# A change to a kernel

A Trainium2 kernel in raw Bass. Each change is traced through the code before it is run; then its result is given, and at the end why.

## The inputs

The reference program's inputs, by name, type and shape:

~~~text
L0_attn_x: float32 [1, 2048, 128]
L0_attn_Wk: float32 [128, 128]
L0_attn_bk: float32 [128]
L0_attn_Wv: float32 [128, 128]
L0_attn_bv: float32 [128]
L0_attn_ln_g: float32 [128]
L0_attn_ln_b: float32 [128]
L0_attn_Wo: float32 [128, 128]
L0_attn_bo: float32 [128]
L0_ffn_Wqkv: float32 [6, 128, 3072]
L0_ffn_q_scale: float32 [6, 64]
L0_ffn_k_scale: float32 [6, 64]
L0_ffn_Wo: float32 [6, 1024, 128]
L0_ffn_ln_g: float32 [6, 128]
L0_ffn_ln_b: float32 [6, 128]
L0_ffn_W1: float32 [6, 128, 682]
L0_ffn_b1: float32 [6, 682]
L0_ffn_W2: float32 [6, 341, 128]
L0_ffn_b2: float32 [6, 128]
L0_c: float32 [1, 128]
L0_wmod: float32 [128, 768]
~~~

## The kernel

This version passes the check below.

~~~python
import numpy as np
import concourse.bass as bass
from concourse import mybir
from contextlib import ExitStack
F32 = mybir.dt.float32
BF16 = mybir.dt.bfloat16
I32 = mybir.dt.int32
ALU = mybir.AluOpType
ACT = mybir.ActivationFunctionType
AX = mybir.AxisListType.X
N, D = 2048, 128
P = 128
NT = N // P
LAYERS, H, DH, W = 6, 16, 64, 32
HP = H // 2
NW = P // W
INNER = H * DH
DI = 341
CH = 512
NC_ = N // CH
NQ = N * D // (P * 4)
KT = [128, 128, DI - 256]
LN_EPS = 1e-5
NORM_GUARD = 1e-24
MASKED = -1e30
RSQRT_MAGIC = 0x5F3759DF
C_ID, C_TRI, C_ONE, C_AVG, C_CEN, C_MASK, C_MASK0 = 0, 128, 256, 384, 512, 640, 704
C_KS, C_RSQ, C_EPS, C_END = 768, 769, 785, 786
R_BKV, R_G, R_B, R_BO, R_END = 0, 256, 384, 512, 640
L_G, L_B, L_B2, L_BA, L_BG, L_END = 0, 1, 2, 3, 6, 9
GATE_BANK, A_BANK = [0, 1, 2], [3, 4, 5]
QK_BANK = [0, 1, 6, 7]
AD_SILU, AD_MOD, AD_XC1, AD_H, AD_KV, AD_PRE, AD_XC2, AD_N, AD_XC3, AD_H2, C_OUT = 4, 18, 21, 37, 40, 97, 129, 145, 152, 168, 170
AA_EXPC, AA_SQ1, AA_HT, AA_KSQ, AA_MEM, AA_SQ2, AA_NT, AA_SQ3, A_XT = range(1, 10)
A_MOD, A_T1, A_KV, A_CUM, A_T2, A_WO, A_T3, C_T = range(1, 9)
FREE = 1
NEWTON = 3
NORM_LINKS = 1 + 2 + 3 * NEWTON
PERM = [[0, 1, 2, 3], [1, 0, 3, 2], [2, 3, 0, 1], [3, 2, 1, 0]]
SIGN = [[1, 1, 1, 1], [-1, 1, -1, 1], [-1, 1, 1, -1], [-1, -1, 1, 1]]
def program(nc, x_d, cst_d, row_d, c_d, wmod_d, wkv_d, woa_d, tab_d, scl_d, wqkv_d, wo_d, w1_d, w2_d, prm_d,
            out_d):
    ctx = ExitStack()
    with ctx:
        def sb(name, shape, dt=F32):
            return ctx.enter_context(nc.sbuf_tensor(name, shape, dt))
        def sem(name):
            return ctx.enter_context(nc.semaphore(name))
        cst = sb("cst", [P, C_END])
        row = sb("row", [P, R_END])
        maskb = sb("maskb", [P, 2, 8, 2 * W], BF16)
        identb = sb("identb", [P, P], BF16)
        mod = sb("mod", [P, 6 * D])
        x1 = sb("x1", [P, NT, D])
        xT = sb("xT", [P, 1 + N])
        wbuf = sb("wbuf", [P, 3 * INNER])
        wo = sb("wo", [P, HP, D])
        w1 = sb("w1", [P, 2 * DI])
        w2 = sb("w2", [P, 3, D])
        prm = sb("prm", [P, LAYERS, L_END])
        pl = sb("pl", [P, L_END])
        scl = sb("scl", [P, LAYERS, 4 * DH])
        tab = sb("tab", [P, NT, 4 * DH])
        tabl = sb("tabl", [P, NT, 4 * DH])
        xs = sb("xs", [P, P])
        sq = sb("sq", [P, 2 * INNER])
        tr = sb("tr", [P, 4, 2, 512])
        t1, t2 = (tr[:, 2 * j:2 * j + 2, :, :].rearrange("p a b n -> p (a b n)") for j in range(2))
        u = sb("u", [P, 2 * INNER])
        ss = sb("ss", [P, 2 * H])
        rn = sb("rn", [P, 2 * H])
        ra = sb("ra", [P, 2 * H])
        vs = sb("vs", [P, 2, HP * DH])
        vf = sb("vf", [P, 2, NW, HP * DH])
        qT = sb("qT", [P, HP, P])
        kT = sb("kT", [P, 2, HP, W + P])
        pr = sb("pr", [P, H, 2 * W])
        mx = sb("mx", [P, H])
        rs = sb("rs", [P, H])
        ri = sb("ri", [P, H])
        pT = sb("pT", [P, HP, P])
        od = sb("od", [P, 2 * INNER])
        o = od[:, 0:INNER]
        oT = od[:, INNER:2 * INNER].rearrange("p (k n) -> p k n", n=P)
        st = sb("st", [P, 512])
        st2 = sb("st2", [P, 512])
        st3 = sb("st3", [P, 512])
        tok = lambda b: b[:, 0:N].rearrange("p (t d) -> p t d", d=D)
        h_keep = od[:, :]
        pre = xT[:, 1:1 + N].rearrange("p (t d) -> p t d", d=D)
        ps = ctx.enter_context(nc.psum_tensor("ps", [P, 8, 512], F32))
        v_scr = nc.dram_tensor("v_scratch", [W + N, 2 * HP * DH], F32, kind="Internal").ap()
        in_x, in_cst, in_vec, in_wa = sem("in_x"), sem("in_cst"), sem("in_vec"), sem("in_wa")
        in_tab, in_prm, zero_row = sem("in_tab"), sem("in_prm"), sem("zero_row")
        in_wqkv, in_wo, in_w12 = sem("in_wqkv"), sem("in_wo"), sem("in_w12")
        cleared, tabs_ready, masks_ready = sem("cleared"), sem("tabs_ready"), sem("masks_ready")
        a_dve, a_act, a_pe = sem("a_dve"), sem("a_act"), sem("a_pe")
        xs_ready, proj_done, v_evac = sem("xs_ready"), sem("proj_done"), sem("v_evac")
        v_stored, v_frames = sem("v_stored"), sem("v_frames")
        squared, rotated, added, sq_summed, link = sem("squared"), sem("rotated"), sem("added"), sem("sq_summed"), sem("link")
        q_normed, k_normed, q_trans, k_trans = sem("q_normed"), sem("k_normed"), sem("q_trans"), sem("k_trans")
        q_evac, k_evac, k_carried = sem("q_evac"), sem("k_evac"), sem("k_carried")
        scored, max_ready, shifted, exp_done = sem("scored"), sem("max_ready"), sem("shifted"), sem("exp_done")
        sum_ready, rsum_ready = sem("sum_ready"), sem("rsum_ready")
        p_trans, p_evac, av_done, o_normed = sem("p_trans"), sem("p_evac"), sem("av_done"), sem("o_normed")
        o_trans, o_evac, y_done, x_added = sem("o_trans"), sem("o_evac"), sem("y_done"), sem("x_added")
        f_xs, f_cen, f_sq, f_var, f_cp = sem("f_xs"), sem("f_cen"), sem("f_sq"), sem("f_var"), sem("f_cp")
        f_std, f_rstd, f_xn, f_aff, f_prm = sem("f_std"), sem("f_rstd"), sem("f_xn"), sem("f_aff"), sem("f_prm")
        f_gate, f_a, f_gelu, f_ag, f_y, f_x = sem("f_gate"), sem("f_a"), sem("f_gelu"), sem("f_ag"), sem("f_y"), sem("f_x")
        out_done = sem("out_done")
        ident = cst[:, C_ID:C_ID + P]
        block = ctx.enter_context(nc.Block())
        fxs = sq[:, 0:N].rearrange("p (c n) -> p c n", n=CH)
        fsq = t1[:, 0:N].rearrange("p (c n) -> p c n", n=CH)
        fxc = t2[:, 0:N].rearrange("p (c n) -> p c n", n=CH)
        fg = u[:, 0:3 * CH].rearrange("p (k n) -> p k n", n=CH)
        avg = cst[:, C_AVG:C_AVG + P]
        cen = cst[:, C_CEN:C_CEN + P]
        @block.sync
        def _(sp):
            for s in (v_evac, k_normed, v_frames, av_done, y_done, proj_done, k_trans, scored, rotated, v_stored, sq_summed,
                      f_ag, f_y, shifted, x_added, o_normed, added, p_trans, o_trans, f_x):
                sp.sem_inc(s, FREE)
            sp.dma_start(x1[:, :, :], x_d.rearrange("(t p) d -> p t d", p=P)).then_inc(in_x, 16)
            sp.dma_start(cst[:, :], cst_d).then_inc(in_cst, 16)
            sp.dma_start(st[:, 0:1], c_d).then_inc(in_vec, 16)
            sp.dma_start(wo[:, 0:6, :], wmod_d.rearrange("p (a d) -> p a d", d=D)).then_inc(in_vec, 16)
            sp.dma_start(row[:, :], row_d.partition_broadcast(P)).then_inc(in_vec, 16)
            sp.dma_start(w1[:, 0:256], wkv_d).then_inc(in_wa, 16)
            sp.dma_start(w1[:, 256:384], woa_d).then_inc(in_wa, 16)
            sp.dma_start(scl[:, :, :], scl_d.partition_broadcast(P)).then_inc(in_tab, 16)
            sp.dma_start(tab[:, :, :], tab_d.rearrange("(t p) c -> p t c", p=P)).then_inc(in_tab, 16)
            sp.dma_start(prm[:, :, :], prm_d).then_inc(in_prm, 16)
            sp.wait_ge(cleared, 1)
            sp.dma_start(v_scr[0:W, :], vf[0:W, 0, 0:2, :].rearrange("p w n -> p (w n)")).then_inc(zero_row, 16)
            sp.wait_ge(zero_row, 16)
            sp.wait_ge(a_pe, A_MOD)
            with sp.Fori(0, LAYERS) as L:
                rows, n_proj, n_y, n_xs = (sp.snap(x) for x in (L * P, L * (6 * NT) + FREE, L * NT + FREE, L * (2 * NT) + 2))
                sp.wait_ge(proj_done, n_proj)
                sp.dma_start(wbuf[:, :], wqkv_d[bass.ds(rows, P), :]).then_inc(in_wqkv, 16)
                sp.wait_ge(y_done, n_y)
                sp.dma_start(wo[:, :, :], wo_d[bass.ds(rows, P), :].rearrange("p (k d) -> p k d", d=D)).then_inc(in_wo, 16)
                sp.wait_ge(xs_ready, n_xs)
                sp.dma_start(w1[:, :], w1_d[bass.ds(rows, P), :]).then_inc(in_w12, 16)
                sp.dma_start(w2[:, :, :], w2_d[bass.ds(rows, P), :].rearrange("p (k d) -> p k d", d=D)).then_inc(in_w12, 16)
                with sp.Fori(0, NT) as t:
                    g = L * NT + t
                    even, odd, n_v, n_fr, n_st, n_av = (sp.snap(x) for x in (t * P, t * P + W, g * 2 + 2 + FREE, g * 64 + FREE, g * 16 + 16 + FREE, g + FREE))
                    sp.wait_ge(v_frames, n_fr)
                    sp.wait_ge(v_evac, n_v)
                    sp.dma_start(v_scr[bass.ds(odd, P), :], vs[:, :, :].rearrange("p a n -> p (a n)")).then_inc(v_stored, 16)
                    sp.wait_ge(av_done, n_av)
                    sp.wait_ge(v_stored, n_st)
                    for a in range(2):
                        for w, first in enumerate((even, odd)):
                            src = v_scr[bass.ds(first, P), a * HP * DH:(a + 1) * HP * DH]
                            sp.dma_start(vf[DH * a:DH * a + DH, a, w:NW:2, :],
                                         src.rearrange("(w p) n -> p w n", p=2 * W)).then_inc(v_frames, 16)
            sp.wait_ge(a_dve, C_OUT)
            sp.dma_start(out_d.rearrange("(t p) d -> p t d", p=P), x1[:, :, :]).then_inc(out_done, 16)
            sp.wait_ge(out_done, 16)
            sp.wait_ge(v_stored, LAYERS * NT * 16 + FREE)
            sp.wait_ge(v_frames, LAYERS * NT * 64 + FREE)
        @block.gpsimd
        def _(pool):
            pool.memset(vf[:, :, :, :], 0.0).then_inc(cleared, 1)
            pool.memset(kT[:, :, :, :], 0.0).then_inc(cleared, 1)
            pool.memset(xT[:, 0:1], 0.0).then_inc(cleared, 1)
            pool.wait_ge(in_cst, 16)
            pool.tensor_copy(identb[:, :], ident).then_inc(masks_ready, 1)
            for m, c in enumerate((C_MASK, C_MASK0)):
                pool.tensor_copy(maskb[:, m, :, :], cst[:, c:c + 2 * W].unsqueeze(1).broadcast_to([P, 8, 2 * W])).then_inc(masks_ready, 1)
            def finish_qk(g):
                pool.wait_ge(k_trans, g * 2 + FREE)
                uh = u[:, :].rearrange("p (j c h d) -> p j c h d", j=2, c=2, d=DH)
                th = tr[:, :, :, :].rearrange("p (j c) s (h d) -> p j c s h d", j=2, d=DH)
                for j in range(2):
                    pool.wait_ge(rotated, g * 4 + 2 * j + 2 + FREE)
                    for x in range(2):
                        lo, hi = slice(32 * x, 32 * x + 32), slice(32 - 32 * x, 64 - 32 * x)
                        pool.tensor_tensor(uh[:, j, :, :, lo], th[:, j, :, 0, :, lo], th[:, j, :, 1, :, hi], ALU.add).then_inc(added, 1)
                pool.wait_ge(link, g * NORM_LINKS + NORM_LINKS)
                for j, done in enumerate((q_normed, k_normed)):
                    pool.wait_ge(added, g * 4 + 2 * j + 2 + FREE)
                    x = u[:, j * INNER:(j + 1) * INNER].rearrange("p (h d) -> p h d", d=DH)
                    pool.tensor_tensor(x, x, rn[:, j * H:(j + 1) * H].unsqueeze(2).broadcast_to([P, H, DH]), ALU.mult).then_inc(done, 1)
            pool.wait_ge(in_tab, 32)
            with pool.Fori(0, LAYERS) as L:
                pool.wait_ge(rotated, L * (4 * NT) + FREE)
                pool.tensor_tensor(tabl[:, :, :], tab[:, :, :],
                                   scl[:, bass.ds(L, 1), :].broadcast_to([P, NT, 4 * DH]), ALU.mult).then_inc(tabs_ready, 1)
                finish_qk(L * NT)
                finish_qk(L * NT + 1)
                with pool.Fori(0, NT - 2) as t:
                    finish_qk(L * NT + t + 2)
        @block.scalar
        def _(act):
            step = [0]
            def did(ins, sem_=a_act):
                step[0] += 1
                ins.then_inc(sem_, 1)
                return step[0]
            act.wait_ge(in_vec, 48)
            assert did(act.activation(st[:, 1:2], st[:, 0:1], ACT.Exp, scale=-1.0)) == AA_EXPC
            act.wait_ge(a_dve, AD_XC1)
            assert did(act.activation(tok(t2), tok(t1), ACT.Square)) == AA_SQ1
            act.wait_ge(a_pe, A_T1)
            assert did(act.activation(u[:, 0:N], ps[:, 0:4, :].rearrange("p b n -> p (b n)"), ACT.Copy)) == AA_HT
            act.wait_ge(a_dve, AD_KV)
            assert did(act.activation(sq[:, 0:N], t1[:, 0:N], ACT.Square)) == AA_KSQ
            act.wait_ge(a_pe, A_CUM)
            assert did(act.activation(t2[:, 0:N], ps[:, 0:4, :].rearrange("p b n -> p (b n)"), ACT.Copy)) == AA_MEM
            act.wait_ge(a_dve, AD_XC2)
            assert did(act.activation(tok(t2), tok(u), ACT.Square)) == AA_SQ2
            act.wait_ge(a_pe, A_T2)
            assert did(act.activation(t1[:, 0:N], ps[:, 4:8, :].rearrange("p b n -> p (b n)"), ACT.Copy)) == AA_NT
            act.wait_ge(a_dve, AD_XC3)
            assert did(act.activation(tok(t2), tok(t1), ACT.Square)) == AA_SQ3
            act.wait_ge(a_pe, A_T3)
            act.wait_ge(cleared, 3)
            assert did(act.activation(xT[:, 1:1 + N], ps[:, 4:8, :].rearrange("p b n -> p (b n)"), ACT.Copy)) == A_XT
            def evac_v(g):
                act.wait_ge(v_stored, g * 16 + FREE)
                for a in range(2):
                    act.wait_ge(proj_done, g * 6 + a + 5 + FREE)
                    act.activation(vs[:, a, :], ps[:, a, :], ACT.Copy).then_inc(v_evac, 1)
            def squares(g, chunks):
                act.wait_ge(sq_summed, g + FREE)
                for c in chunks:
                    act.wait_ge(proj_done, g * 6 + c + 1 + FREE)
                    act.activation(sq[:, c * 512:c * 512 + 512], ps[:, QK_BANK[c], :], ACT.Square).then_inc(squared, 1)
            def probabilities(g):
                act.wait_ge(shifted, g + 1 + FREE)
                act.activation(pr[:, :, :], pr[:, :, :], ACT.Exp, scale=8.0).then_inc(exp_done, 1)
            def evac_p(g):
                act.wait_ge(av_done, g + FREE)
                for b in range(2):
                    act.wait_ge(p_trans, g * 2 + b + 1 + FREE)
                    act.activation(pT[:, 4 * b:4 * b + 4, :], bank(2 + b), ACT.Copy).then_inc(p_evac, 1)
            def evac_qk(g):
                act.wait_ge(scored, g + FREE)
                act.activation(kT[:, :, :, 0:W], kT[:, :, :, P:P + W], ACT.Copy, scale=cst[:, C_KS:C_KS + 1]).then_inc(k_carried, 1)
                for b in range(2):
                    act.wait_ge(q_trans, g * 2 + b + 1)
                    act.activation(qT[:, 4 * b:4 * b + 4, :], bank(2 + b), ACT.Copy).then_inc(q_evac, 1)
                act.wait_ge(k_carried, g + 1)
                for b in range(2):
                    act.wait_ge(k_trans, g * 2 + b + 1 + FREE)
                    for a in range(2):
                        r = slice(DH * a, DH * a + DH)
                        act.activation(kT[r, a, 4 * b:4 * b + 4, W:W + P], bank(2 + b)[r], ACT.Copy).then_inc(k_evac, 1)
            def evac_o(g):
                act.wait_ge(y_done, g + FREE)
                for b in range(2):
                    act.wait_ge(o_trans, g * 2 + b + 1 + FREE)
                    act.activation(oT[:, 4 * b:4 * b + 4, :], bank(2 + b), ACT.Copy).then_inc(o_evac, 1)
            def bank(b):
                return ps[:, b, :].rearrange("p (a n) -> p a n", n=P)
            with act.Fori(0, LAYERS) as L:
                for t in range(2):
                    squares(L * NT + t, range(4))
                    evac_v(L * NT + t)
                evac_qk(L * NT)
                with act.Fori(0, NT - 2) as t:
                    g = L * NT + t
                    squares(g + 2, (0, 1))
                    probabilities(g)
                    squares(g + 2, (2, 3))
                    evac_v(g + 2)
                    evac_p(g)
                    evac_qk(g + 1)
                    evac_o(g)
                for t in (NT - 2, NT - 1):
                    g = L * NT + t
                    probabilities(g)
                    evac_p(g)
                    if t < NT - 1:
                        evac_qk(g + 1)
                    evac_o(g)
                def square(c):
                    act.wait_ge(f_cen, L * NC_ + c + 1)
                    act.activation(fsq[:, c, :], ps[:, c % 2, :], ACT.Square).then_inc(f_sq, 1)
                def deviation(c):
                    act.wait_ge(f_var, L * NC_ + c + 1)
                    act.activation(fsq[:, c, :], ps[:, 2 + c % 2, :], ACT.Sqrt, bias=cst[:, C_EPS:C_EPS + 1]).then_inc(f_std, 1)
                square(0)
                for c in range(NC_):
                    if c + 1 < NC_:
                        square(c + 1)
                    deviation(c)
                for c in range(NC_):
                    act.wait_ge(f_ag, L * (3 * NC_) + 3 * c + FREE)
                    act.wait_ge(f_y, L * NC_ + c + FREE)
                    for k in range(3):
                        act.wait_ge(f_gate, L * (3 * NC_) + 3 * c + k + 1)
                        act.activation(fg[0:KT[k], k, :], ps[0:KT[k], GATE_BANK[k], :], ACT.Gelu,
                                       bias=pl[0:KT[k], L_BG + k:L_BG + k + 1]).then_inc(f_gelu, 1)
        @block.tensor
        def _(pe):
            step = [0]
            def did(ins):
                step[0] += 1
                ins.then_inc(a_pe, 1)
                return step[0]
            def tile(b, t):
                return ps[:, b + t // 4, (t % 4) * P:(t % 4) * P + P]
            pe.wait_ge(a_dve, AD_SILU)
            for j in range(2):
                mm = pe.matmul(ps[:, 6 + j, 0:384], st2[:, 0:P], wo[:, 3 * j:3 * j + 3, :], start=True, stop=True)
            assert did(mm) == A_MOD
            pe.wait_ge(a_dve, AD_H)
            for t in range(NT):
                mm = pe.transpose(tile(0, t), tok(sq)[:, t, :], ident)
            assert did(mm) == A_T1
            pe.wait_ge(a_act, AA_HT)
            pe.wait_ge(a_dve, AD_MOD)
            pe.wait_ge(in_wa, 32)
            for t in range(NT):
                mm = pe.matmul(ps[:, t // 2, (t % 2) * 256:(t % 2) * 256 + 256], u[:, t * P:t * P + P], w1[:, 0:256], start=True, stop=True)
            assert did(mm) == A_KV
            pe.wait_ge(a_dve, AD_PRE)
            for t in range(NT):
                mm = pe.matmul(tile(0, t), cst[:, C_TRI:C_TRI + P], tok(u)[:, t, :], start=True, stop=(t == 0))
                if t:
                    mm = pe.matmul(tile(0, t), cst[:, C_ONE:C_ONE + P], pre[:, t, :], start=False, stop=True)
            assert did(mm) == A_CUM
            pe.wait_ge(a_dve, AD_N)
            for t in range(NT):
                mm = pe.transpose(tile(4, t), tok(u)[:, t, :], ident)
            assert did(mm) == A_T2
            pe.wait_ge(a_act, AA_NT)
            for t in range(NT):
                mm = pe.matmul(tile(0, t), t1[:, t * P:t * P + P], w1[:, 256:384], start=True, stop=True)
            assert did(mm) == A_WO
            pe.wait_ge(a_dve, AD_H2)
            for t in range(NT):
                mm = pe.transpose(tile(4, t), tok(t1)[:, t, :], ident)
            assert did(mm) == A_T3
            def project(g, before):
                pe.wait_ge(xs_ready, g * 2 + 2)
                pe.wait_ge(v_evac, g * 2 + FREE)
                for c, bk in enumerate(QK_BANK + [0, 1]):
                    if c == 2:
                        pe.wait_ge(o_normed, before + FREE)
                    if c >= 4:
                        pe.wait_ge(rotated, g * 4 + c - 3 + FREE)
                    pe.matmul(ps[:, bk, :], xs[:, :], wbuf[:, c * 512:c * 512 + 512],
                              start=True, stop=True).then_inc(proj_done, 1)
            def transpose4(b, src, done):
                for j in range(4):
                    mm = pe.transpose(ps[:, 2 + b, j * P:j * P + P], src[:, (4 * b + j) * P:(4 * b + j + 1) * P], ident)
                mm.then_inc(done, 1)
            def transpose_qk(g):
                pe.wait_ge(q_normed, g + 1)
                transpose4(0, u[:, 0:INNER], q_trans)
                transpose4(1, u[:, 0:INNER], q_trans)
                pe.wait_ge(k_normed, g + 1 + FREE)
                for b in range(2):
                    pe.wait_ge(q_evac, g * 2 + b + 1)
                    transpose4(b, u[:, INNER:2 * INNER], k_trans)
            def scores(g, m):
                pe.wait_ge(k_evac, g * 4 + 4)
                pe.wait_ge(q_evac, g * 2 + 2)
                pe.wait_ge(shifted, g + FREE)
                for b in range(2):
                    bk = ps[:, 4 + b, :]
                    pe.matmul(bk, identb[:, :], maskb[:, m, :, :].rearrange("p h n -> p (h n)"), start=True, stop=True)
                    for j in range(4):
                        hp = 4 * b + j
                        for w in range(NW):
                            last = pe.matmul(ps[W * w:W * w + W, 4 + b, j * P:j * P + P], qT[:, hp, W * w:W * w + W],
                                             kT[:, :, hp, W * w:W * w + 2 * W], start=False, stop=True,
                                             skip_group_check=True)
                last.then_inc(scored, 1)
            def transpose_p(g):
                pe.wait_ge(exp_done, g + 1)
                pe.wait_ge(x_added, g + FREE)
                pf = pr[:, :, :].rearrange("p h n -> p (h n)")
                transpose4(0, pf, p_trans)
                transpose4(1, pf, p_trans)
            def values(g, projected):
                pe.wait_ge(rotated, projected * 4 + FREE)
                pe.wait_ge(v_frames, g * 64 + 64 + FREE)
                pe.wait_ge(p_evac, g * 2 + 2)
                pe.wait_ge(o_normed, g + FREE)
                for hp in range(HP):
                    for w in range(NW):
                        last = pe.matmul(ps[W * w:W * w + W, 6 + hp // 4, (hp % 4) * P:(hp % 4) * P + P],
                                         pT[:, hp, W * w:W * w + W], vf[:, :, w, hp * DH:hp * DH + DH],
                                         start=True, stop=True)
                last.then_inc(av_done, 1)
            def transpose_o(g, gk):
                pe.wait_ge(o_normed, g + 1 + FREE)
                for b in range(2):
                    pe.wait_ge(k_evac, gk * 4 - 2 + 2 * b)
                    transpose4(b, o, o_trans)
            def project_o(g):
                for k in range(HP):
                    pe.wait_ge(o_evac, g * 2 + 1 + k // 4)
                    mm = pe.matmul(ps[:, 2, 0:P], wo[:, k, :], oT[:, k, :], start=(k == 0), stop=(k == HP - 1))
                mm.then_inc(y_done, 1)
            pe.wait_ge(masks_ready, 3)
            with pe.Fori(0, LAYERS) as L:
                pe.wait_ge(in_wqkv, L * 16 + 16)
                pe.wait_ge(in_wo, L * 16 + 16)
                project(L * NT, L * NT)
                project(L * NT + 1, L * NT)
                transpose_qk(L * NT)
                scores(L * NT, 1)
                with pe.Fori(0, NT - 2) as t:
                    g = L * NT + t
                    project(g + 2, g)
                    transpose_p(g)
                    values(g, g + 3)
                    transpose_qk(g + 1)
                    transpose_o(g, g + 2)
                    project_o(g)
                    scores(g + 1, 0)
                for t in (NT - 2, NT - 1):
                    g = L * NT + t
                    transpose_p(g)
                    values(g, L * NT + NT)
                    if t < NT - 1:
                        transpose_qk(g + 1)
                    transpose_o(g, g + 2 if t < NT - 1 else g + 1)
                    project_o(g)
                    if t < NT - 1:
                        scores(g + 1, 0)
                def centre(c):
                    f = L * NC_ + c
                    pe.wait_ge(f_xs, f * 2 + 2)
                    if c >= 2:
                        pe.wait_ge(f_cp, f - 1)
                    pe.matmul(ps[:, c % 2, :], cen, fxs[:, c, :], start=True, stop=True).then_inc(f_cen, 1)
                def variance(c):
                    f = L * NC_ + c
                    pe.wait_ge(f_sq, f + 1)
                    if c >= 2:
                        pe.wait_ge(f_std, f - 1)
                    pe.matmul(ps[:, 2 + c % 2, :], avg, fsq[:, c, :], start=True, stop=True).then_inc(f_var, 1)
                centre(0)
                for c in range(NC_):
                    if c + 1 < NC_:
                        centre(c + 1)
                    variance(c)
                pe.wait_ge(f_cp, L * NC_ + NC_)
                pe.wait_ge(f_std, L * NC_ + NC_)
                pe.wait_ge(in_w12, L * 32 + 32)
                for c in range(NC_):
                    f = L * NC_ + c
                    pe.wait_ge(f_aff, f + 1)
                    for k in range(3):
                        if c:
                            pe.wait_ge(f_gelu, L * (3 * NC_) + 3 * c - 2 + k)
                        pe.matmul(ps[0:KT[k], GATE_BANK[k], :], w1[:, DI + 128 * k:DI + 128 * k + KT[k]], fxs[:, c, :],
                                  start=True, stop=True).then_inc(f_gate, 1)
                        if c:
                            pe.wait_ge(f_ag, L * (3 * NC_) + 3 * c - 2 + k + FREE)
                        pe.matmul(ps[0:KT[k], A_BANK[k], :], w1[:, 128 * k:128 * k + KT[k]], fxs[:, c, :],
                                  start=True, stop=True).then_inc(f_a, 1)
                    if c >= 2:
                        pe.wait_ge(f_x, f - 1 + FREE)
                    for k in range(3):
                        pe.wait_ge(f_ag, L * (3 * NC_) + 3 * c + k + 1 + FREE)
                        mm = pe.matmul(ps[:, 6 + c % 2, :], w2[0:KT[k], k, :], fg[0:KT[k], k, :], start=(k == 0), stop=(k == 2))
                    mm.then_inc(f_y, 1)
            pe.wait_ge(f_x, LAYERS * NC_ + FREE)
            for t in range(NT):
                mm = pe.transpose(tile(0, t), xT[:, 1 + t * P:1 + t * P + P], ident)
            assert did(mm) == C_T
        @block.vector
        def _(v):
            step = [0]
            def did(ins):
                step[0] += 1
                ins.then_inc(a_dve, 1)
                v.wait_ge(a_dve, step[0])
                return step[0]
            def rsqrt(y, s, a):
                yield lambda: v.tensor_scalar(a.bitcast(I32), s.bitcast(I32), 1, None, ALU.arith_shift_right)
                yield lambda: v.tensor_scalar(y.bitcast(I32), a.bitcast(I32), -1.0, float(RSQRT_MAGIC), ALU.mult, ALU.add)
                for _ in range(NEWTON):
                    yield lambda: v.scalar_tensor_tensor(a, y, -0.5, y, ALU.mult, ALU.mult)
                    yield lambda: v.tensor_tensor(a, a, s, ALU.mult)
                    yield lambda: v.scalar_tensor_tensor(y, a, 1.5, y, ALU.add, ALU.mult)
            def centre(dst, src):
                do = did
                do(v.tensor_reduce(st[:, 0:NT], src, AX, ALU.add))
                do(v.tensor_scalar(st[:, 0:NT], st[:, 0:NT], -1.0 / D, None, ALU.mult))
                return do(v.tensor_tensor(dst, src, st[:, 0:NT].unsqueeze(2).broadcast_to([P, NT, D]), ALU.add))
            def normalise(dst, src, square, squared_step):
                v.wait_ge(a_act, squared_step)
                did(v.tensor_reduce(st[:, 0:NT], square, AX, ALU.add))
                did(v.tensor_scalar(st[:, 0:NT], st[:, 0:NT], 1.0 / D, LN_EPS, ALU.mult, ALU.add))
                for newton in rsqrt(st2[:, 0:NT], st[:, 0:NT], st3[:, 0:NT]):
                    did(newton())
                return did(v.tensor_tensor(dst, src, st2[:, 0:NT].unsqueeze(2).broadcast_to([P, NT, D]), ALU.mult))
            def over_tiles(r):
                return r.unsqueeze(1).broadcast_to([P, NT, D])
            def quat_mul(dst, a, b, tmp, conj):
                sg = lambda i, c: SIGN[i][c] * (-1 if conj and PERM[i][c] else 1)
                for c in range(4):
                    did(v.scalar_tensor_tensor(dst[:, :, c], a[:, :, 0], float(sg(0, c)), b[:, :, c], ALU.mult, ALU.mult))
                for i in range(1, 4):
                    for c in range(4):
                        did(v.tensor_tensor(tmp, a[:, :, i], b[:, :, PERM[i][c]], ALU.mult))
                        n = did(v.tensor_tensor(dst[:, :, c], dst[:, :, c], tmp, ALU.add if sg(i, c) > 0 else ALU.subtract))
                return n
            quats = lambda b: b[:, 0:N].rearrange("p (q c) -> p q c", c=4)
            v.wait_ge(a_act, AA_EXPC)
            did(v.tensor_scalar(st[:, 2:3], st[:, 1:2], 1.0, None, ALU.add))
            did(v.reciprocal(st[:, 3:4], st[:, 2:3]))
            did(v.tensor_tensor(st[:, 4:5], st[:, 3:4], st[:, 0:1], ALU.mult))
            v.wait_ge(in_cst, 16)
            assert did(v.tensor_scalar(st2[:, 0:P], cst[:, C_ONE:C_ONE + P], st[:, 4:5], None, ALU.mult)) == AD_SILU
            v.wait_ge(a_pe, A_MOD)
            for j in range(2):
                did(v.tensor_copy(mod[:, 384 * j:384 * j + 384], ps[:, 6 + j, 0:384]))
            sa, ca, ga, sb_, cb, gb = (mod[:, D * j:D * j + D] for j in range(6))
            for m in (ca, cb):
                did(v.tensor_scalar(m, m, 1.0, None, ALU.add))
            for m in (ga, gb):
                did(v.tensor_scalar(st3[:, 0:D], m, 0.0, None, ALU.is_ge))
                did(v.tensor_scalar(st3[:, 0:D], st3[:, 0:D], 2.0, -1.0, ALU.mult, ALU.add))
                did(v.tensor_scalar(st3[:, D:2 * D], m, -1.0, 0.25, ALU.mult, ALU.max))
                did(v.tensor_tensor(m, m, st3[:, D:2 * D], ALU.max))
                n = did(v.tensor_tensor(m, m, st3[:, 0:D], ALU.mult))
            assert n == AD_MOD, n
            v.wait_ge(in_x, 16)
            n = centre(tok(t1), x1[:, :, :])
            assert n == AD_XC1, n
            normalise(tok(t1), tok(t1), tok(t2), AA_SQ1)
            did(v.tensor_tensor(tok(t1), tok(t1), over_tiles(ca), ALU.mult))
            n = did(v.tensor_tensor(tok(sq), tok(t1), over_tiles(sa), ALU.add))
            assert n == AD_H, n
            v.wait_ge(a_pe, A_KV)
            did(v.tensor_copy(h_keep, sq[:, 0:N]))
            kv = ps[:, :, :].rearrange("p b (t n) -> p (b t) n", n=256)
            did(v.tensor_tensor(tok(t2), kv[:, :, D:2 * D], over_tiles(row[:, R_BKV + D:R_BKV + 2 * D]), ALU.add))
            n = did(v.tensor_tensor(tok(t1), kv[:, :, 0:D], over_tiles(row[:, R_BKV:R_BKV + D]), ALU.add))
            assert n == AD_KV, n
            v.wait_ge(a_act, AA_KSQ)
            did(v.tensor_reduce(st[:, :], quats(sq), AX, ALU.add))
            did(v.tensor_scalar(st[:, :], st[:, :], NORM_GUARD, None, ALU.max))
            for newton in rsqrt(st2[:, :], st[:, :], st3[:, :]):
                did(newton())
            did(v.tensor_tensor(quats(t1), quats(t1), st2[:, :].unsqueeze(2).broadcast_to([P, NQ, 4]), ALU.mult))
            quat_mul(quats(u), quats(t2), quats(t1), st[:, :], False)
            n = did(v.tensor_copy(pre[:, 1, :], tok(u)[:, 0, :]))
            for t in range(2, NT):
                n = did(v.tensor_tensor(pre[:, t, :], pre[:, t - 1, :], tok(u)[:, t - 1, :], ALU.add))
            assert n == AD_PRE, n
            v.wait_ge(a_act, AA_MEM)
            quat_mul(quats(sq), quats(t2), quats(t1), st[:, :], True)
            did(v.tensor_tensor(tok(sq), tok(sq), cst[:, C_RSQ:C_RSQ + NT].unsqueeze(2).broadcast_to([P, NT, D]), ALU.mult))
            n = centre(tok(u), tok(sq))
            assert n == AD_XC2, n
            normalise(tok(u), tok(u), tok(t2), AA_SQ2)
            did(v.tensor_tensor(tok(u), tok(u), over_tiles(row[:, R_G:R_G + D]), ALU.mult))
            n = did(v.tensor_tensor(tok(u), tok(u), over_tiles(row[:, R_B:R_B + D]), ALU.add))
            assert n == AD_N, n
            v.wait_ge(a_pe, A_WO)
            y = ps[:, 0:4, :].rearrange("p b (t d) -> p (b t) d", d=D)
            did(v.tensor_tensor(tok(t1), y, over_tiles(row[:, R_BO:R_BO + D]), ALU.add))
            did(v.tensor_tensor(t1[:, 0:N], t1[:, 0:N], h_keep, ALU.add))
            did(v.tensor_tensor(tok(t1), tok(t1), over_tiles(ga), ALU.mult))
            did(v.tensor_tensor(x1[:, :, :], x1[:, :, :], tok(t1), ALU.add))
            n = centre(tok(t1), x1[:, :, :])
            assert n == AD_XC3, n
            normalise(tok(t1), tok(t1), tok(t2), AA_SQ3)
            did(v.tensor_tensor(tok(t1), tok(t1), over_tiles(cb), ALU.mult))
            n = did(v.tensor_tensor(tok(t1), tok(t1), over_tiles(sb_), ALU.add))
            assert n == AD_H2, n
            def stage(t, g):
                v.wait_ge(proj_done, g * 6 + FREE)
                v.tensor_scalar(xs[0:64, :], xT[0:64, bass.ds(t * P + 1, P)], 1.0, None, ALU.mult).then_inc(xs_ready, 1)
                v.tensor_scalar(xs[64:P, :], xT[64:P, bass.ds(t * P, P)], 1.0, None, ALU.mult).then_inc(xs_ready, 1)
            def rotate(t, g):
                v.wait_ge(added, g * 4 + FREE)
                for c in range(4):
                    v.wait_ge(squared, g * 4 + c + 1)
                    q = ps[:, QK_BANK[c], :].rearrange("p (h d) -> p h d", d=DH).unsqueeze(1).broadcast_to([P, 2, 8, DH])
                    j = 2 * (c // 2)
                    cs = tabl[:, bass.ds(t, 1), j * DH:(j + 2) * DH].rearrange("p a (s d) -> p s a d", d=DH).broadcast_to([P, 2, 8, DH])
                    v.tensor_tensor(tr[:, c, :, :].rearrange("p s (h d) -> p s h d", d=DH), q, cs, ALU.mult).then_inc(rotated, 1)
            def sum_squares(g):
                v.wait_ge(squared, g * 4 + 4)
                v.tensor_reduce(ss[:, :], sq[:, :].rearrange("p (h d) -> p h d", d=DH), AX, ALU.add).then_inc(sq_summed, 1)
            def inv_norms(g):
                v.wait_ge(sq_summed, g + 1 + FREE)
                v.wait_ge(k_normed, g + FREE)
                v.tensor_scalar(ss[:, :], ss[:, :], NORM_GUARD, None, ALU.max).then_inc(link, 1)
                for n, newton in enumerate(rsqrt(rn[:, :], ss[:, :], ra[:, :])):
                    v.wait_ge(link, g * NORM_LINKS + n + 1)
                    newton().then_inc(link, 1)
            def shift_by_max(g):
                v.wait_ge(scored, g + 1 + FREE)
                v.wait_ge(p_trans, g * 2 + FREE)
                s = ps[:, 4:6, :].rearrange("p b (h n) -> p (b h) n", n=2 * W)
                v.tensor_reduce(mx[:, :], s, AX, ALU.max).then_inc(max_ready, 1)
                v.wait_ge(max_ready, g + 1)
                v.tensor_tensor(pr[:, :, :], s, mx[:, :].unsqueeze(2).broadcast_to([P, H, 2 * W]), ALU.subtract).then_inc(shifted, 1)
            def inv_sums(g):
                v.wait_ge(exp_done, g + 1)
                v.tensor_reduce(rs[:, :], pr[:, :, :], AX, ALU.add).then_inc(sum_ready, 1)
                v.wait_ge(sum_ready, g + 1)
                v.reciprocal(ri[:, :], rs[:, :]).then_inc(rsum_ready, 1)
            def output(g):
                v.wait_ge(rsum_ready, g + 1)
                v.wait_ge(av_done, g + 1 + FREE)
                v.wait_ge(o_trans, g * 2 + FREE)
                a = ps[:, 6:8, :].rearrange("p b (h n) -> p (b h) n", n=DH)
                v.tensor_tensor(o.rearrange("p (h n) -> p h n", n=DH), a,
                                ri[:, :].unsqueeze(2).broadcast_to([P, H, DH]), ALU.mult).then_inc(o_normed, 1)
            def add_x(t, g):
                v.wait_ge(y_done, g + 1 + FREE)
                xt = xT[:, bass.ds(t * P + 1, P)]
                v.tensor_tensor(xt, ps[:, 2, 0:P], xt, ALU.add).then_inc(x_added, 1)
            v.wait_ge(in_prm, 16)
            v.wait_ge(a_act, A_XT)
            with v.Fori(0, LAYERS) as L:
                v.wait_ge(f_x, L * NC_ + FREE)
                v.tensor_copy(pl[:, :], prm[:, bass.ds(L, 1), :].rearrange("p a n -> p (a n)")).then_inc(f_prm, 1)
                stage(0, L * NT)
                v.wait_ge(tabs_ready, L + 1)
                for t in range(2):
                    if t:
                        stage(t, L * NT + t)
                    rotate(t, L * NT + t)
                    sum_squares(L * NT + t)
                    inv_norms(L * NT + t)
                with v.Fori(0, NT - 2) as t:
                    g = L * NT + t
                    stage(t + 2, g + 2)
                    shift_by_max(g)
                    rotate(t + 2, g + 2)
                    inv_sums(g)
                    sum_squares(g + 2)
                    output(g)
                    inv_norms(g + 2)
                    add_x(t, g)
                for t in (NT - 2, NT - 1):
                    g = L * NT + t
                    shift_by_max(g)
                    inv_sums(g)
                    output(g)
                    add_x(t, g)
                v.wait_ge(x_added, L * NT + NT + FREE)
                for c in range(NC_):
                    v.tensor_copy(fxs[0:64, c, :], xT[0:64, 1 + c * CH:1 + c * CH + CH]).then_inc(f_xs, 1)
                    v.tensor_copy(fxs[64:P, c, :], xT[64:P, c * CH:c * CH + CH]).then_inc(f_xs, 1)
                for c in range(NC_):
                    f = L * NC_ + c
                    v.wait_ge(f_sq, f + 1)
                    v.tensor_copy(fxc[:, c, :], ps[:, c % 2, :]).then_inc(f_cp, 1)
                def normalise_chunk(c):
                    f = L * NC_ + c
                    v.wait_ge(f_std, f + 1)
                    v.reciprocal(fsq[:, c, :], fsq[:, c, :]).then_inc(f_rstd, 1)
                    v.wait_ge(f_rstd, f + 1)
                    v.tensor_tensor(fxs[:, c, :], fxc[:, c, :], fsq[:, c, :], ALU.mult).then_inc(f_xn, 1)
                    v.wait_ge(f_xn, f + 1)
                    v.wait_ge(f_prm, L + 1)
                    v.tensor_scalar(fxs[:, c, :], fxs[:, c, :], pl[:, L_G:L_G + 1], pl[:, L_B:L_B + 1], ALU.mult, ALU.add).then_inc(f_aff, 1)
                normalise_chunk(0)
                for c in range(NC_):
                    f = L * NC_ + c
                    if c + 1 < NC_:
                        normalise_chunk(c + 1)
                    for k in range(3):
                        i = L * (3 * NC_) + 3 * c + k + 1
                        v.wait_ge(f_a, i)
                        v.wait_ge(f_gelu, i)
                        g_ = fg[0:KT[k], k, :]
                        v.scalar_tensor_tensor(g_, ps[0:KT[k], A_BANK[k], :], pl[0:KT[k], L_BA + k:L_BA + k + 1], g_,
                                               ALU.add, ALU.mult).then_inc(f_ag, 1)
                    v.wait_ge(f_y, f + 1 + FREE)
                    xt = xT[:, 1 + c * CH:1 + c * CH + CH]
                    v.scalar_tensor_tensor(xt, ps[:, 6 + c % 2, :], pl[:, L_B2:L_B2 + 1], xt, ALU.add, ALU.add).then_inc(f_x, 1)
            v.wait_ge(a_pe, C_T)
            y = ps[:, 0:4, :].rearrange("p b (t d) -> p (b t) d", d=D)
            did(v.tensor_tensor(tok(t1), y, over_tiles(gb), ALU.mult))
            n = did(v.tensor_tensor(x1[:, :, :], x1[:, :, :], tok(t1), ALU.add))
            assert n == C_OUT, n
def rotary_tables():
    f = np.float32
    half = np.arange(0, DH, 2, dtype=f)
    inv_freq = (f(1) / np.power(f(10000), half / f(DH))).astype(f)
    pos = np.arange(N, dtype=f)
    freqs = (pos[:, None] * inv_freq[None, :]).astype(f).astype(np.float64)
    base = ((half + f(0.4 * DH)) / f(1.4 * DH)).astype(np.float64)
    scale = base[None, :] ** ((np.arange(N) % P - P // 2) / (W // 2))[:, None]
    cos, sin = np.cos(freqs), np.sin(freqs)
    parts = []
    for s in (scale, 1.0 / scale):
        parts += [cos * s, cos * s, sin * s, -sin * s]
    carry = np.tile(base ** (P / (W // 2)), P // len(base))
    return np.concatenate(parts, 1).astype(f), carry.astype(f)
def constants(carry):
    c = np.zeros((P, C_END), np.float32)
    i = np.arange(P)
    c[:, C_ID:C_ID + P] = np.eye(P)
    c[:, C_TRI:C_TRI + P] = i[:, None] <= i[None, :]
    c[:, C_ONE:C_ONE + P] = 1
    c[:, C_AVG:C_AVG + P] = 1 / D
    c[:, C_CEN:C_CEN + P] = np.eye(P) - 1 / D
    q, k = i[:, None] % W, np.arange(2 * W)[None, :]
    seen = (k >= q) & (k <= q + W)
    c[:, C_MASK:C_MASK + 2 * W] = np.where(seen, 0, MASKED)
    c[:, C_MASK0:C_MASK0 + 2 * W] = np.where(seen & ((i[:, None] >= W) | (k >= W)), 0, MASKED)
    c[:, C_KS] = carry
    c[:, C_RSQ:C_RSQ + NT] = 1 / np.sqrt(np.arange(1, N + 1).reshape(NT, P).T)
    c[:, C_EPS] = LN_EPS
    return c
def kernel(**inputs):
    import concourse.bacc as bacc
    from concourse.bass_utils import run_bass_kernel_spmd
    a = {k: np.asarray(v) for k, v in inputs.items()}
    f = np.float32
    tab, carry = rotary_tables()
    wqkv = a["L0_ffn_Wqkv"]
    v = wqkv[:, :, 2 * INNER:].reshape(LAYERS, D, HP, 2, DH).transpose(0, 1, 3, 2, 4).reshape(LAYERS, D, INNER)
    qs, ks = a["L0_ffn_q_scale"], a["L0_ffn_k_scale"]
    w2 = np.zeros((LAYERS, 3 * P, D), f)
    w2[:, :DI] = a["L0_ffn_W2"]
    prm = np.zeros((P, LAYERS, L_END), f)
    prm[:, :, L_G], prm[:, :, L_B], prm[:, :, L_B2] = a["L0_ffn_ln_g"].T, a["L0_ffn_ln_b"].T, a["L0_ffn_b2"].T
    for k, n in enumerate(KT):
        prm[:n, :, L_BA + k] = a["L0_ffn_b1"][:, P * k:P * k + n].T
        prm[:n, :, L_BG + k] = a["L0_ffn_b1"][:, DI + P * k:DI + P * k + n].T
    arrays = {
        "x": a["L0_attn_x"][0],
        "cst": constants(carry),
        "row": np.concatenate([a["L0_attn_bk"], a["L0_attn_bv"], a["L0_attn_ln_g"], a["L0_attn_ln_b"], a["L0_attn_bo"]]),
        "c": a["L0_c"].reshape(D, 1),
        "wmod": a["L0_wmod"],
        "wkv": np.concatenate([a["L0_attn_Wk"].T, a["L0_attn_Wv"].T], 1),
        "woa": a["L0_attn_Wo"].T,
        "tab": tab,
        "scl": np.concatenate([qs, qs, ks, ks], 1),
        "wqkv": np.concatenate([wqkv[:, :, :2 * INNER], v], 2).reshape(LAYERS * D, 3 * INNER),
        "wo": a["L0_ffn_Wo"].reshape(LAYERS, HP, P, D).transpose(0, 2, 1, 3).reshape(LAYERS * P, HP * D),
        "w1": a["L0_ffn_W1"].reshape(LAYERS * D, 2 * DI),
        "w2": w2.reshape(LAYERS, 3, P, D).transpose(0, 2, 1, 3).reshape(LAYERS * P, 3 * D),
        "prm": prm,
    }
    arrays = {f"in_{k}": np.ascontiguousarray(x) for k, x in arrays.items()}
    nc = bacc.Bacc("TRN2", target_bir_lowering=False, num_devices=1)
    args = [nc.dram_tensor(k, x.shape, mybir.dt.from_np(x.dtype), kind="ExternalInput").ap() for k, x in arrays.items()]
    out = nc.dram_tensor("out", [N, D], F32, kind="ExternalOutput").ap()
    program(nc, *args, out)
    r = run_bass_kernel_spmd(nc, [arrays], core_ids=[0])
    return r.results[0]["out"].reshape(1, N, D)
~~~

## The check

Each version is built for the chip and then run in the instruction-level simulator with its race detector on. The run must end, and the outputs must be finite and agree with the reference within bounds. A version can fail by a data race, a semaphore race, a deadlock, NaN or inf, wrong values, a read of memory that it has not written, or a refusal by the build. The simulator fills memory that was never written with NaN and refuses most reads of bytes that still belong to an earlier tile. The race detector takes semaphore waits and drains, with what follows from them, as order. Queue order serves between TensorE's matmuls and transposes, except in the row-tile case below; on another engine it does not order a compute instruction's write after an earlier compute instruction's read, whatever the distance. It also counts as data races, when nothing orders them, two engines on one PSUM bank and 32-partition quadrant, reads included; two matmuls from different row tiles of one tiling mode into one bank and quadrant; and two Pool instructions in which different Q7 cores both read or both write the same 16 partitions, the cores being counted from each operand's start partition. A wait on an engine's compute instruction covers its earlier compute instructions. Most reads of SBUF or PSUM bytes last written under another tensor's name are refused, padding included.

## Change 1, to the kernel above

~~~diff
--- before.py
+++ after.py
@@ -29,7 +29,7 @@
 R_BKV, R_G, R_B, R_BO, R_END = 0, 256, 384, 512, 640
 L_G, L_B, L_B2, L_BA, L_BG, L_END = 0, 1, 2, 3, 6, 9
 GATE_BANK, A_BANK = [0, 1, 2], [3, 4, 5]
-QK_BANK = [0, 1, 6, 7]
+QK_BANK, V_BANK = [0, 1, 6, 7], [2, 3]
 AD_SILU, AD_MOD, AD_XC1, AD_H, AD_KV, AD_PRE, AD_XC2, AD_N, AD_XC3, AD_H2, C_OUT = 4, 18, 21, 37, 40, 97, 129, 145, 152, 168, 170
 AA_EXPC, AA_SQ1, AA_HT, AA_KSQ, AA_MEM, AA_SQ2, AA_NT, AA_SQ3, A_XT = range(1, 10)
 A_MOD, A_T1, A_KV, A_CUM, A_T2, A_WO, A_T3, C_T = range(1, 9)
@@ -224,7 +224,7 @@
                 act.wait_ge(v_stored, g * 16 + FREE)
                 for a in range(2):
                     act.wait_ge(proj_done, g * 6 + a + 5 + FREE)
-                    act.activation(vs[:, a, :], ps[:, a, :], ACT.Copy).then_inc(v_evac, 1)
+                    act.activation(vs[:, a, :], ps[:, V_BANK[a], :], ACT.Copy).then_inc(v_evac, 1)
             def squares(g, chunks):
                 act.wait_ge(sq_summed, g + FREE)
                 for c in chunks:
@@ -249,7 +249,7 @@
                     act.wait_ge(k_trans, g * 2 + b + 1 + FREE)
                     for a in range(2):
                         r = slice(DH * a, DH * a + DH)
-                        act.activation(kT[r, a, 4 * b:4 * b + 4, W:W + P], bank(2 + b)[r], ACT.Copy).then_inc(k_evac, 1)
+                        act.activation(kT[r, a, 4 * b:4 * b + 4, W:W + P], bank(b)[r], ACT.Copy).then_inc(k_evac, 1)
             def evac_o(g):
                 act.wait_ge(y_done, g + FREE)
                 for b in range(2):
@@ -339,26 +339,27 @@
             assert did(mm) == A_T3
             def project(g, before):
                 pe.wait_ge(xs_ready, g * 2 + 2)
-                pe.wait_ge(v_evac, g * 2 + FREE)
-                for c, bk in enumerate(QK_BANK + [0, 1]):
+                pe.wait_ge(x_added, before + FREE)
+                pe.wait_ge(rotated, g * 4 + FREE)
+                for c, bk in enumerate(QK_BANK + V_BANK):
                     if c == 2:
                         pe.wait_ge(o_normed, before + FREE)
-                    if c >= 4:
-                        pe.wait_ge(rotated, g * 4 + c - 3 + FREE)
+                    if c == 4:
+                        pe.wait_ge(v_evac, g * 2 + FREE)
                     pe.matmul(ps[:, bk, :], xs[:, :], wbuf[:, c * 512:c * 512 + 512],
                               start=True, stop=True).then_inc(proj_done, 1)
-            def transpose4(b, src, done):
+            def transpose4(bk, src, b, done):
                 for j in range(4):
-                    mm = pe.transpose(ps[:, 2 + b, j * P:j * P + P], src[:, (4 * b + j) * P:(4 * b + j + 1) * P], ident)
+                    mm = pe.transpose(ps[:, bk, j * P:j * P + P], src[:, (4 * b + j) * P:(4 * b + j + 1) * P], ident)
                 mm.then_inc(done, 1)
-            def transpose_qk(g):
+            def transpose_qk(g, projected):
                 pe.wait_ge(q_normed, g + 1)
-                transpose4(0, u[:, 0:INNER], q_trans)
-                transpose4(1, u[:, 0:INNER], q_trans)
+                for b in range(2):
+                    transpose4(2 + b, u[:, 0:INNER], b, q_trans)
                 pe.wait_ge(k_normed, g + 1 + FREE)
-                for b in range(2):
-                    pe.wait_ge(q_evac, g * 2 + b + 1)
-                    transpose4(b, u[:, INNER:2 * INNER], k_trans)
+                pe.wait_ge(rotated, projected * 4 - 2 + FREE)
+                for b in range(2):
+                    transpose4(b, u[:, INNER:2 * INNER], b, k_trans)
             def scores(g, m):
                 pe.wait_ge(k_evac, g * 4 + 4)
                 pe.wait_ge(q_evac, g * 2 + 2)
@@ -373,32 +374,36 @@
                                              kT[:, :, hp, W * w:W * w + 2 * W], start=False, stop=True,
                                              skip_group_check=True)
                 last.then_inc(scored, 1)
-            def transpose_p(g):
+            def transpose_p(g, projected):
                 pe.wait_ge(exp_done, g + 1)
+                pf = pr[:, :, :].rearrange("p h n -> p (h n)")
+                for b in range(2):
+                    pe.wait_ge(v_evac, projected * 2 - 1 + b + FREE)
+                    transpose4(2 + b, pf, b, p_trans)
+            def values(g, projected):
+                pe.wait_ge(v_frames, g * 64 + 64 + FREE)
+                pe.wait_ge(o_normed, g + FREE)
+                for b in range(2):
+                    pe.wait_ge(rotated, projected * 4 - 1 + b + FREE)
+                    pe.wait_ge(p_evac, g * 2 + 1 + b)
+                    for j in range(4):
+                        hp = 4 * b + j
+                        for w in range(NW):
+                            last = pe.matmul(ps[W * w:W * w + W, 6 + b, j * P:j * P + P],
+                                             pT[:, hp, W * w:W * w + W], vf[:, :, w, hp * DH:hp * DH + DH],
+                                             start=True, stop=True)
+                last.then_inc(av_done, 1)
+            def transpose_o(g, transposed):
+                pe.wait_ge(o_normed, g + 1 + FREE)
+                for b in range(2):
+                    pe.wait_ge(q_evac, transposed * 2 - 1 + b)
+                    transpose4(2 + b, o, b, o_trans)
+            def project_o(g, transposed):
+                pe.wait_ge(k_evac, transposed * 4 - 2)
                 pe.wait_ge(x_added, g + FREE)
-                pf = pr[:, :, :].rearrange("p h n -> p (h n)")
-                transpose4(0, pf, p_trans)
-                transpose4(1, pf, p_trans)
-            def values(g, projected):
-                pe.wait_ge(rotated, projected * 4 + FREE)
-                pe.wait_ge(v_frames, g * 64 + 64 + FREE)
-                pe.wait_ge(p_evac, g * 2 + 2)
-                pe.wait_ge(o_normed, g + FREE)
-                for hp in range(HP):
-                    for w in range(NW):
-                        last = pe.matmul(ps[W * w:W * w + W, 6 + hp // 4, (hp % 4) * P:(hp % 4) * P + P],
-                                         pT[:, hp, W * w:W * w + W], vf[:, :, w, hp * DH:hp * DH + DH],
-                                         start=True, stop=True)
-                last.then_inc(av_done, 1)
-            def transpose_o(g, gk):
-                pe.wait_ge(o_normed, g + 1 + FREE)
-                for b in range(2):
-                    pe.wait_ge(k_evac, gk * 4 - 2 + 2 * b)
-                    transpose4(b, o, o_trans)
-            def project_o(g):
                 for k in range(HP):
                     pe.wait_ge(o_evac, g * 2 + 1 + k // 4)
-                    mm = pe.matmul(ps[:, 2, 0:P], wo[:, k, :], oT[:, k, :], start=(k == 0), stop=(k == HP - 1))
+                    mm = pe.matmul(ps[:, 0, 0:P], wo[:, k, :], oT[:, k, :], start=(k == 0), stop=(k == HP - 1))
                 mm.then_inc(y_done, 1)
             pe.wait_ge(masks_ready, 3)
             with pe.Fori(0, LAYERS) as L:
@@ -406,25 +411,25 @@
                 pe.wait_ge(in_wo, L * 16 + 16)
                 project(L * NT, L * NT)
                 project(L * NT + 1, L * NT)
-                transpose_qk(L * NT)
+                transpose_qk(L * NT, L * NT + 2)
                 scores(L * NT, 1)
                 with pe.Fori(0, NT - 2) as t:
                     g = L * NT + t
                     project(g + 2, g)
-                    transpose_p(g)
+                    transpose_p(g, g + 3)
                     values(g, g + 3)
-                    transpose_qk(g + 1)
+                    transpose_qk(g + 1, g + 3)
                     transpose_o(g, g + 2)
-                    project_o(g)
+                    project_o(g, g + 2)
                     scores(g + 1, 0)
                 for t in (NT - 2, NT - 1):
-                    g = L * NT + t
-                    transpose_p(g)
-                    values(g, L * NT + NT)
+                    g, end = L * NT + t, L * NT + NT
+                    transpose_p(g, end)
+                    values(g, end)
                     if t < NT - 1:
-                        transpose_qk(g + 1)
-                    transpose_o(g, g + 2 if t < NT - 1 else g + 1)
-                    project_o(g)
+                        transpose_qk(g + 1, end)
+                    transpose_o(g, end)
+                    project_o(g, end)
                     if t < NT - 1:
                         scores(g + 1, 0)
                 def centre(c):
@@ -616,7 +621,7 @@
             def add_x(t, g):
                 v.wait_ge(y_done, g + 1 + FREE)
                 xt = xT[:, bass.ds(t * P + 1, P)]
-                v.tensor_tensor(xt, ps[:, 2, 0:P], xt, ALU.add).then_inc(x_added, 1)
+                v.tensor_tensor(xt, ps[:, 0, 0:P], xt, ALU.add).then_inc(x_added, 1)
             v.wait_ge(in_prm, 16)
             v.wait_ge(a_act, A_XT)
             with v.Fori(0, LAYERS) as L:
~~~

### Trace

1. The diff, hunk by hunk.
   - Constants: `QK_BANK, V_BANK = [0, 1, 6, 7], [2, 3]`. V projections leave PSUM banks 0,1 for 2,3.
   - `evac_v`: reads `ps[:, V_BANK[a], :]`.
   - `evac_qk`: the k half reads `bank(b)`, banks 0,1; q stays on `bank(2 + b)`.
   - `project`: adds an `x_added` wait and a wait for the whole of `rotated`; `v_evac` moves from the start to `c == 4`; the per-chunk `rotated` waits for c = 4,5 go.
   - `transpose4`: takes an explicit bank.
   - `transpose_qk`: q into 2,3, then a `rotated` wait, then k into 0,1; the `q_evac` waits before k go.
   - `transpose_p`: waits on `v_evac`; its `x_added` wait goes.
   - `values`: waits per bank on `rotated` and `p_evac`.
   - `transpose_o`: waits on `q_evac` instead of `k_evac`. `project_o`: y in bank 0, with waits on `k_evac` and `x_added`.
   - Calls: new second arguments. `add_x`: reads bank 0.

2. Conventions. `FREE` is 1, and the SP block pre-increments `v_evac`, `rotated`, `x_added`, `o_normed`, `k_normed` and others. V half a of tile n is evacuated at `v_evac` = 2n+a+2. Chunk c of tile n is rotated at 4n+c+2. `q_evac` and `k_evac` have no offset.

3. QK projection, banks 0,1,6,7. In a middle trip, `project(g+2, g)` waits for `rotated` ≥ 4(g+2)+1, so all chunks of tile g+1 are rotated; `rotate` itself waits for `squared`, so ACT's read is covered too. Bank 0 also held y of tile g-1: `x_added` ≥ g+1 covers that read. Banks 0,1 also held k of tile g: `scores(g)`, earlier on PE, waited for `k_evac` ≥ 4g+4. Banks 6,7: `o_normed` ≥ g+1 at `c == 2` means output(g-1) is read. All four banks are ordered.

4. V projection, banks 2,3, middle trip. The last user was `transpose_o(g-1)`; `project_o(g-1)` waited for both `o_evac` values. V of tile g+1 is covered by `v_evac` ≥ 2(g+2)+1. For the prologue, `project(L*NT+1)` waits for `v_evac` ≥ 3 (layer 0), so V(0) is out. Ordered.

5. P transposes in 2,3: `projected * 2 - 1 + b + FREE` with projected = g+3 is 2g+6+b, exactly V half b of tile g+2. In the tail, `end` gives 2·end+b, the last tile's V. This wait is what frees banks 2,3 from V within the loop, and the following `transpose_qk(g + 1, g + 3)` inherits it. It also needs P out of 2,3: `values` waits for `p_evac` ≥ 2g+2 first.

6. What frees banks 2,3 for the first `transpose_qk`, which no `transpose_p` precedes? The prologue on PE is
   `project(L * NT, L * NT)`, `project(L * NT + 1, L * NT)`, `transpose_qk(L * NT, L * NT + 2)`.
   At layer 0, `project(1, 0)` waits for `xs_ready` ≥ 4, `x_added` ≥ 1, `rotated` ≥ 5, `o_normed` ≥ 1, `v_evac` ≥ 3, then writes V(1) into banks 2 and 3. Next comes `pe.wait_ge(q_normed, g + 1)`, that is q_normed ≥ 1, and at once `transpose4(2 + b, u[:, 0:INNER], b, q_trans)` writes banks 2 and 3. The `rotated` wait stands after these writes and concerns banks 0,1 anyway. V(1) is out only at `v_evac` ≥ 5, and no wait names that value before the writes.

7. Could `q_normed` ≥ 1 imply that V(1) is evacuated? Pool's `finish_qk(0)` needs `k_trans` ≥ 1 (initial), `rotated` ≥ 3 and 5, `link` ≥ 12 (NORM_LINKS = 1+2+9), and `added` ≥ 3. Of these, `rotated` and `link` come from DVE's `rotate(0)` and `inv_norms(0)`, which rest on `squared` ≥ 4 and `k_normed` ≥ 1 (initial); `added` comes from Pool's own adds, behind `rotated`. On ACT the order is `squares(0)`, `evac_v(0)`, `squares(1)`, `evac_v(1)`, `evac_qk(0)`. The chain reaches only `squares(0)`; `evac_v(1)` is later. `xs_ready` ≥ 4 comes from `stage(1)`, which waits for `proj_done` ≥ 7, tile 0 only. `v_evac` ≥ 3 reaches `evac_v(0)`. So no path leads from ACT's reads of V(1) to PE's q transposes.

8. Is the overlap likely in time as well? `stage(1)` follows `inv_norms(0)` on the DVE queue, so the norms of tile 0 are issued before `project(1)` can start. Pool has one elementwise multiply for q left while PE runs six matmuls. The q transposes can therefore follow the V(1) matmul into bank 3 closely, while ACT still has squares of tile 1 and both halves of `evac_v(1)` to do, the latter also held by `v_stored` ≥ 17. TensorE writes and ScalarE reads then meet on bank 2 or 3 in all quadrants, with the V data also overwritten. The Trainium skill's PSUM page states that two engines on one bank and quadrant are not arbitrated but raise a collision, and that colliding readers mostly get wrong data. The race needs no particular timing for the detector, since nothing orders the pair.

9. K transposes in 0,1: `projected * 4 - 2 + FREE` is 4(g+3)-1 = 4g+11 in the loop, chunk 1 of tile g+2; in the prologue it is 7, chunk 1 of tile 1. Bank 0's y is older, behind the `x_added` wait in `project`. This part closes.

10. `values`: 4(g+3)-1+b+1 is 4g+12+b, chunks 2 and 3 of tile g+2, matching banks 6 and 7. The o transposes' `q_evac` ≥ 2(g+2)-1+b covers q of tile g+1, half b. `project_o` waits for `k_evac` ≥ 4(g+2)-2, both halves of bank 0 of tile g+1. In the tail `end` gives the same counts for tile NT-1.

11. Deadlock? `transpose_p(g)` now needs `evac_v(g+2)`, which precedes `evac_p(g)` on ACT and needs `v_stored` of g+1. SP stores g+1 after the frames of g, which need `av_done` of g-1 only. The k transposes need `rotate(g+2)`, which stands before `inv_sums(g)` on DVE and needs tile g+1's `added`, resting on k transposes of g. No cycle appears. New operands keep the old shapes, and y fits one bank.

12. Weighing. The loop and tail counts agree. The prologue lets q transposes of a layer's first tile write banks 2,3 with no order after ACT's reads of the second tile's V. It is met in layer 0 before any output and does not depend on schedule for detection. Wrong values would be a consequence met later. The forecast is a data race on PSUM banks 2 and 3.

Verdict before the run: it fails with a data race (chance of passing: 3 in 100).

### Result

The version failed with a data race.

~~~text
PsumBankConflict: PSUM bank conflict (core 0): Activation READ(ps) and the earlier PE WRITE(ps) both use PSUM bank 2, partitions 0-31, and nothing orders them: the earlier instruction is PE instruction #129 and engine Activation is only synchronized with PE instructions through #124.
Prior Instruction I-842 :  PE Matmult out=[dt.float32@ps_set+1408:[[4096, 128], [1, 128]]] in=[dt.float32@cst_set:[[786, 128], [1, 128]], dt.float32@u_set+384:[[2048, 128], [1, 128]]] start_tensor_calc=True stop_tensor_calc=True is_transpose=True tile_size=(128, 128) tile_position=(0, 0)  update:S[q_trans]++1
Current Instruction I-400 : ACT Activation wait:S[proj_done]>=R[Activation_tmp_397] out=[dt.float32@vs_set:[[1024, 128], [1, 512]]] in=[dt.float32@ps_set+1024:[[4096, 128], [1, 512]], 0, 1, 0] func=ActivationFunctionType.Copy  update:S[v_evac]++1
~~~

## Trying a fix

Step 6 found it. PE #129 writes ps_set+1408 from u_set+384: bank 2, fourth q transpose of half 0, ending in `q_trans`. The Activation read of ps_set+1024 into vs_set is `evac_v(1)`, half 0. The missing `v_evac` wait belongs inside `transpose_qk`, per half.

~~~diff
--- before.py
+++ after.py
@@ -356,4 +356,5 @@
                 pe.wait_ge(q_normed, g + 1)
                 for b in range(2):
+                    pe.wait_ge(v_evac, projected * 2 - 1 + b + FREE)
                     transpose4(2 + b, u[:, 0:INNER], b, q_trans)
                 pe.wait_ge(k_normed, g + 1 + FREE)
~~~

In the prologue of layer 0 the new counts are 4 and 5, exactly the two V halves of tile 1; each later layer shifts with `projected`. Loop and tail repeat counts that `transpose_p` already waited for. `evac_v(1)` stands before `evac_qk(0)` on ACT and needs only the store of tile 0, so no cycle arises. The remaining risk is a bank handover that the first race hid; the recounted ones all close. Chance of passing: 91 in 100.

The patched version passed the check.

The pass confirms that the race on V of tile 1 was the only fault the check met. The patched version was not run on a chip. The patch cures it, one half at a time: in each layer the first q transposes into bank 2 + b now wait for ACT's copy of half b of the second tile's V. The forecast's "needs only the store of tile 0" is false: `evac_v(1)` also waits for `proj_done` ≥ 12 + a, which `project` gives earlier on PE.

## Why change 1 failed

The deciding rule is the check's: two engines on one PSUM bank and quadrant must be ordered. Before the change, V sat in banks 0 and 1, apart from the q transposes in 2 and 3. A chip could give wrong values too: the transposes may overwrite V before it is copied. That was not tried on a chip.

The trace in hindsight. The forecast before the first run was right; steps 6 and 7 decided it.

Step 9 is false in the tail: "behind the `x_added` wait in `project`". A layer's last `project` asks, in layer 0, for `x_added` ≥ NT-2, which covers y of tile NT-4. Y of tile NT-3 is covered by `exp_done`, through `shift_by_max(NT-2)`, which follows `add_x` on DVE.

Step 11 is false: "need `av_done` of g-1 only"; the frames also wait for `v_stored`.

Step 8's "one elementwise multiply for q left" is a timing guess; Pool's adds may still run.

The pass of the patched version settles, for the simulator, the deadlock doubt and the counts of steps 9 and 10.

To carry over. When a change moves a result into PSUM banks that another stage already uses, check the prologue separately: the wait that frees those banks inside the loop may sit in a stage that the prologue never runs.
